# A change to a kernel

A Trainium2 kernel in raw Bass. Each change is traced through the code before it is run; then its result is given, and at the end why.

## The inputs

From the reference program:

~~~python
kernel_name = 'mk_macaron_d1_jaxref_r8_ea4a94'
~~~

The reference program's inputs, by name, type and shape:

~~~text
L0_attn_x: float32 [4, 1024, 128]
L0_attn_w_down_q: float32 [64, 128]
L0_attn_w_down_kv: float32 [64, 128]
L0_attn_w_up_q: float32 [1024, 64]
L0_attn_w_up_k: float32 [1024, 64]
L0_attn_w_up_v: float32 [1024, 64]
L0_attn_w_out: float32 [128, 1024]
L0_attn_ln_scale: float32 [128]
L0_attn_ln_bias: float32 [128]
L0_ffn_Wg: float32 [8, 128, 128]
L0_ffn_Wu: float32 [8, 128, 128]
L0_ffn_Wd: float32 [8, 128, 128]
L0_ffn_Wr: float32 [128, 8]
L0_ffn_temperature: float32 [1]
~~~

## The kernel

This version passes the check below. Parts that the changes do not touch are left out, as marked.

~~~python
from contextlib import ExitStack
import numpy as np
import concourse.bass as bass
from concourse import mybir
F32 = mybir.dt.float32
F16 = mybir.dt.float16
ALU = mybir.AluOpType
ACT = mybir.ActivationFunctionType
AX = mybir.AxisListType
B, S, D = 4, 1024, 128
H, DH = 16, 64
E, I = 8, 128
P = 128
T = B * S
NT = T // P
NQ = T // 512
TB = S // P
PAIRS = H // 2
UNITS = B * PAIRS
GROUPS = UNITS // 2
HALF = H * DH // 2
EPS = 1e-5
ZONE_LOW = float(0.5 - np.log(4.0 / 3.0))
CENTER = float(1.0 / np.e)
Z_LOW = float(np.log(ZONE_LOW / (1.0 - ZONE_LOW)))
MAX_SCALE = 64.0
def rope_tables():
    inv_freq = 1.0 / 10000.0 ** (np.arange(0, DH, 2, dtype=np.float32) / DH)
    freqs = np.outer(np.arange(S, dtype=np.float32), inv_freq)
    cos = np.concatenate([np.cos(freqs), np.cos(freqs)], -1)[:, ::2]
    sin = np.concatenate([np.sin(freqs), np.sin(freqs)], -1)[:, ::2]
    return np.stack([np.tile(cos.T[:DH // 2], (4, 1)), np.tile(sin.T[:DH // 2], (4, 1))], 1).astype(np.float32)
def up_columns(wq, wk):
    four = np.stack([np.transpose(w)[:, i::2] for w in (wq, wk) for i in range(2)], 1)
    return np.concatenate([four, four], 0)
def build(nc, x, wg, wu, wd, wr, temp, wdq, wdkv, wup_in, wuv, wo, lns, lnb, rope, out):
    with ExitStack() as ctx:
        def sb(name, shape, dt=F32):
            return ctx.enter_context(nc.sbuf_tensor(name, shape, dt))
        def sem(name):
            return ctx.enter_context(nc.semaphore(name))
        ps = ctx.enter_context(nc.psum_tensor("ps", [P, 8, 512], F32))
        xg = sb("xg", [P, B + 2, TB, D])
        xs = xg[:, 1:B + 1].rearrange("p b t d -> p (b t) d")
        ident = sb("ident", [P, P])
# ... lines 46 to 53 left out
        GT = (B + 2) * TB
        stat6 = sb("stat6", [P, GT, 6])
        m_dif = sb("mean_dif", [P, GT])
        tanh_bias = sb("tanh_bias", [P, 2])
# ... lines 58 to 62 left out
        CV = 2 * DH + 1
# ... lines 64 to 73 left out
        def carve(n, dt=F32):
            words = n if dt is F32 else n // 2
            a = area[:, area_at[0]:area_at[0] + words]
            area_at[0] += words
            assert area_at[0] <= big, area_at
            return a if dt is F32 else a.bitcast(dt)
        FFN_WORDS, RING = 9 * 1024, 4
# ... lines 81 to 92 left out
        s_wch, s_wcr = sem("wc_hi_done"), sem("wc_read")
# ... lines 94 to 99 left out
            def load_x(c):
                sp.dma_start(xs[:, 8 * c:8 * c + 8, :], x_v[:, 8 * c:8 * c + 8, :]).then_inc(s_x[c], 16)
# ... lines 102 to 111 left out
        def load_scalar(act):
            act.dma_start(rtemp[:, 0:1], temp.rearrange("(p a) -> p a", a=1).broadcast_to([P, 1])).then_inc(s_small, 16)
            for r in range(2):
                act.dma_start(wdn[:, 0, r, :], wdq).then_inc(s_small, 16)
                act.dma_start(wdn[:, 1, r, :], wdkv).then_inc(s_small, 16)
            act.dma_start(lnsb[:, 0:1], lns.rearrange("(p a) -> p a", a=1)).then_inc(s_small, 16)
            act.dma_start(lnsb[:, 1:2], lnb.rearrange("(p a) -> p a", a=1)).then_inc(s_small, 16)
            act.dma_start(st_v.rearrange("p (j r) -> p j r", j=PAIRS), wuv.rearrange("(j p) r -> p j r", p=P)).then_inc(s_small, 16)
            act.dma_start(st_o.rearrange("p (j d) -> p j d", j=PAIRS), wo.rearrange("(j p) d -> p j d", p=P)).then_inc(s_small, 16)
        def high_half(act, n):
            src, hi, _ = split[n]
            act.wait_ge(s_w[n], 16)
            nc.scalar.copy(hi, src).then_inc(s_hi, 1)
        def low_halves(pool):
            for n, (src, hi, lo) in enumerate(split):
                pool.wait_ge(s_w[n], 16)
                pool.wait_ge(s_hi, n + 1)
                nc.gpsimd.tensor_tensor(lo, src, hi, ALU.subtract).then_inc(s_lo, 1)
        def identities(pool):
            nc.gpsimd.memset(ident[:], 0.0).then_inc(s_idz, 1)
            nc.gpsimd.memset(ident16[:], 0.0).then_inc(s_idz, 1)
            pool.wait_ge(s_idz, 2)
            for m in (ident, ident16):
                nc.gpsimd.affine_select(out=m[:], in_=m[:], compare_op=ALU.not_equal, fill=1.0, base=0,
                                        pattern=[[-1, P]], channel_multiplier=1).then_inc(s_id, 1)
            pool.wait_ge(s_id, 2)
            nc.gpsimd.memset(cv_all[:, :, DH:DH + 1], 1.0).then_inc(s_c0, 1)
        def constants(v):
            nc.vector.memset(tanh_bias[:, 0:1], (0.5 - CENTER) * 0.5 / 0.1).then_inc(s_c0, 1)
            nc.vector.memset(tanh_bias[:, 1:2], (0.5 - CENTER) * 0.5 / 0.3).then_inc(s_c0, 1)
            for e in range(E):
                nc.vector.memset(rev[:, e:e + 1], float(E - e)).then_inc(s_c0, 1)
            nc.vector.memset(xg[:, 0], 0.0).then_inc(s_c0, 1)
            nc.vector.memset(xg[:, B + 1], 0.0).then_inc(s_c0, 1)
            nc.vector.memset(mm[:], 0.0).then_inc(s_mmz, 1)
        def latent_out_product(pe):
            for g in range(2):
                for hh in range(2):
                    rows = slice(64 * hh, 64 * hh + 64)
                    for j in range(4 * g, 4 * g + 4):
                        last = nc.tensor.matmul(ps[rows, 6 + g, D * (j % 4):D * (j % 4) + D], st_v[rows, DH * j:DH * j + DH],
                                                st_o[rows, D * j:D * j + D], start=True, stop=True)
                last.then_inc(s_wc, 1)
        def latent_out_high(act, g):
            act.wait_ge(s_wc, g + 1)
            nc.scalar.copy(wc_hi[:, 4 * g:4 * g + 4, :], ps[:, 6 + g, :].rearrange("p (j d) -> p j d", d=D)).then_inc(s_wch, 1)
        def latent_out_low(v, g):
            v.wait_ge(s_wch, g + 1)
            nc.vector.tensor_tensor(wc_lo[:, 4 * g:4 * g + 4, :], ps[:, 6 + g, :].rearrange("p (j d) -> p j d", d=D),
                                    wc_hi[:, 4 * g:4 * g + 4, :], ALU.subtract).then_inc(s_wcr, 1)
        def up_high(act, w):
            act.wait_ge(s_up, 16)
            nc.scalar.copy(wup[:, w, 0, :], st_up[:, w, :]).then_inc(s_uph, 1)
        def up_low(pool, n):
            pool.wait_ge(s_uph, n + 1)
            nc.gpsimd.tensor_tensor(wup[:, n, 1, :], st_up[:, n, :], wup[:, n, 0, :], ALU.subtract).then_inc(s_upl, 1)
        def inverse_root(link, v_eps, minus_half, root, tmp, result):
            i32 = mybir.dt.int32
            link(lambda: nc.vector.tensor_scalar(root.bitcast(i32), v_eps.bitcast(i32), -0.5, float(0x5F3759DF), ALU.mult, ALU.add))
            link(lambda: nc.vector.tensor_scalar(minus_half, v_eps, -0.5, None, ALU.mult), 2)
            for n in range(3):
                link(lambda: nc.vector.tensor_tensor(tmp, minus_half, root, ALU.mult))
                link(lambda: nc.vector.tensor_tensor(tmp, tmp, root, ALU.mult))
                link(lambda n=n: nc.vector.scalar_tensor_tensor(result if n == 2 else root, tmp, 1.5, root, ALU.add, ALU.mult))
        def chain(v, s, base):
            at = [0]
            def link(make, back=1):
                done = base + (at[0] + 1 - back)
                if done > 0:
                    v.wait_ge(s, done)
                make().then_inc(s, 1)
                at[0] += 1
            return link, at
# ... lines 185 to 190 left out
            def stats(n):
                xj = xg[:, g + n // TB, n % TB, :]
                at[0] += 1
                nc.vector.bn_stats(stat6[:, g * TB + n, :], xj).then_inc(s_chain, 1)
            made = []
            def do(make, back=1):
                made.append(lambda: link(make, back))
# ... lines 198 to 214 left out
            def last():
                assert at[0] == count, at
                v.wait_ge(s_chain, base + count)
                if twice:
                    nc.vector.tensor_scalar(plus1, rt, 1.0, None, ALU.add)
                nc.vector.scalar_tensor_tensor(nm, m_, -1.0, rt, ALU.mult, ALU.mult).then_inc(s_done, 1)
# ... lines 221 to 228 left out
        def clear(v, n):
            if n > 8:
                v.wait_ge(s_qz, 8)
                nc.vector.memset(qk["K2"][64:65, (n - 9) // 2, (n - 9) % 2, :], -MAX_SCALE).then_inc(s_qz, 1)
                return
            if n < 8:
                t_ = qk[("Q2", "K2")[n // 4]][:, (n // 2) % 2, n % 2, :]
            else:
                t_ = cx
            nc.vector.memset(t_, 0.0).then_inc(s_qz, 1)
# ... lines 239 to 263 left out
        def ffn(name, at):
            area_at[0] = at
            xn = carve(2 * 512).rearrange("p (s j d) -> p s j d", s=2, j=4)
            gate = carve(2 * 512).rearrange("p (s n) -> p s n", s=2)
            gw = carve(2 * 512).rearrange("p (s n) -> p s n", s=2)
            hw = carve(2 * 512).rearrange("p (s n) -> p s n", s=2)
            w_rows = carve(2 * P).rearrange("p (t n) -> p t n", t=2)
            w_by_expert = carve(TB * E).rearrange("p (e t) -> p e t", e=E)
            w_all = carve(RING * 512).rearrange("p (s n) -> p s n", s=RING)
            z, th, w, fb, oh = (carve(TB * E).rearrange("p (t e) -> p t e", e=E) for _ in range(5))
            def temporaries(p):
                bank, small = (6, ps[:, 7, 256:256 + 3 * TB]) if p == 0 and not first else (5, ps[:, 4, 8 * GT:8 * GT + 3 * TB])
                parts = ps[:, bank, :].rearrange("p (c n) -> p c n", n=TB * E)
                return (parts[:, 0:2, :], parts[:, 2:4, :], *(parts[:, c, :].rearrange("p (t e) -> p t e", e=E) for c in range(4, 8)),
                        *(small[:, TB * c:TB * c + TB] for c in range(3)))
            t01 = carve(2 * TB * E).rearrange("p (a n) -> p a n", a=2)
            r1, r2, r3, r4, r5 = (carve(TB) for _ in range(5))
            assert area_at[0] <= at + FFN_WORDS
            first = name == "f1"
            s_ch, s_rstd = sem(name + "_norm_chain"), sem(name + "_rstd")
            s_xnd = sem(name + "_xn_by_vector")
            s_xn, s_xT, s_xhi, s_xlo = (sem(name + n) for n in ("_xn", "_xT", "_xT_hi", "_xT_lo"))
            s_z, s_zr, s_th, s_tt, s_ex = (sem(name + n) for n in ("_logits", "_logits_read", "_tanh", "_tanh_dist", "_abs_tanh"))
            s_rc, s_routed = sem(name + "_route_chain"), sem(name + "_route_done")
            s_wr, s_wt = sem(name + "_w_rows"), sem(name + "_w_rows_stored")
            s_wa = [sem(f"{name}_w_on_all_{n}") for n in range(RING)]
            s_wo = sem(name + "_w_rows_out")
            w_out = nc.dram_tensor(name + "_w_rows_in_dram", (B, E, S), F32).ap()
            s_g, s_u = (sem(name + n) for n in ("_gate", "_up"))
            s_si, s_gw, s_hw = sem(name + "_silu"), sem(name + "_gate_weighted"), sem(name + "_h")
            s_dn = sem(name + "_down")
            s_y = sem(name + "_y_added")
            (g_hi, g_lo), (u_hi, u_lo) = (w_ffn[n] for n in ("wg", "wu"))
            ROUTE_LINKS, WC_AT = 25, 14
            def transposed(p, a):
                return 6 if first and p == 0 and a == 1 else 7
            def turns(body):
                for t in range(B):
                    body(t, t == B - 1)
            def sync(sp):
                o_v = out.rearrange("(n p) d -> p n d", p=P)
                def weights_to_all(i, t, k):
                    if k == 0:
                        sp.wait_ge(s_wo, 16 * (t + 1))
                    if i >= RING:
                        sp.wait_ge(s_gw, i - (RING - 1))
                    row = w_out[t, k % E, 512 * (k // E):512 * (k // E) + 512].unsqueeze(0)
                    sp.dma_start(w_all[:, i % RING, :], row.broadcast_to([P, 512])).then_inc(s_wa[i % RING], 16)
                def rows_out(t):
                    sp.wait_ge(s_wt, t + 1)
                    sp.dma_start(w_out[t].rearrange("e (n q) -> (e n) q", q=P), w_rows[0:E * TB, t % 2, :]).then_inc(s_wo, 16)
                def write_out(n0, n1, added):
                    sp.wait_ge(s_y, added)
                    sp.dma_start(o_v[:, n0:n1, :], xs[:, n0:n1, :]).then_inc(s_out, 16)
                def turn(t, last):
                    for k in range(16):
                        weights_to_all(t * 16 + k, t, k)
                        if not last and k == 15:
                            rows_out(t + 1)
                        if not first and t > 0 and k == 8:
                            write_out(TB * (t - 1), TB * t, 2 * t + 1)
                def end():
                    if first:
                        sp.wait_ge(s_rope, 16)
                    else:
                        write_out(TB * (B - 1), TB * (B - 1) + 4, 2 * B)
                        write_out(TB * (B - 1) + 4, TB * B, 2 * B + 1)
                        sp.wait_ge(s_out, (B + 1) * 16)
                start = [lambda: load_sync(sp)] if first else []
                return start + [lambda: rows_out(0)], [lambda: turns(turn), end]
            def tensor(pe):
                def transpose(p, a):
                    pe.wait_ge(s_xn, 2 * p + (a + 1))
                    if a == 1 and not (first and p == 0):
                        pe.wait_ge(s_xlo, 2 * p + 1)
                    elif p > 0:
                        pe.wait_ge(s_y, 2 * p - 1)
                    for j in range(4):
                        last = nc.tensor.transpose(ps[:, transposed(p, a), P * j:P * j + P], xn[:, a, j, :], ident[:])
                    last.then_inc(s_xT, 1)
                def router(p):
                    pe.wait_ge(s_xlo, 2 * p + 2)
                    for j in range(TB):
                        cols = bass.ds(p * S + P * j, P)
                        for k, (a, b) in enumerate(((xt_hi, wr_hi), (xt_hi, wr_lo), (xt_lo, wr_hi))):
                            last = nc.tensor.matmul(ps[:, 7, E * j:E * j + E], a[:, cols], b[:],
                                                    start=(j == 0 and k == 0), stop=(k == 2), skip_group_check=True)
                    last.then_inc(s_z, 1)
                def weight_rows(p):
                    pe.wait_ge(s_routed, p + 1)
                    if p > 0:
                        pe.wait_ge(s_y, 2 * p)
                    nc.tensor.transpose(ps[0:E * TB, 6, 0:P], w_by_expert.rearrange("p e t -> p (e t)"), ident[:]).then_inc(s_wr, 1)
                def gate_up(i, t, k):
                    e, b = k % E, k % 2
                    cols = bass.ds(t * S + 512 * (k // E), 512)
                    for w_h, w_l, bank, read, done in ((g_hi, g_lo, 0, s_si, s_g), (u_hi, u_lo, 2, s_hw, s_u)):
                        if not (t == 0 and k < 2):
                            pe.wait_ge(read, i - 1)
                        o = ps[:, bank + b, :]
                        nc.tensor.matmul(o, w_h[:, e, :], xt_hi[:, cols], start=True, stop=False)
                        nc.tensor.matmul(o, w_h[:, e, :], xt_lo[:, cols], start=False, stop=False)
                        nc.tensor.matmul(o, w_l[:, e, :], xt_hi[:, cols], start=False, stop=True).then_inc(done, 1)
                def down(i, t, k, last_turn):
                    e, b = k % E, k % 2
                    if k == 0:
                        pe.wait_ge(s_wt, t + 1)
                    if k == E:
                        if last_turn:
                            pe.wait_ge(s_y, 2 * t + 1)
                        else:
                            pe.wait_ge(s_zr, t + 2)
                    pe.wait_ge(s_hw, i + 1)
                    for j in range(4):
                        last = nc.tensor.matmul(ps[:, 6 + k // E, P * j:P * j + P], hw[:, b, P * j:P * j + P], wd32[:, e, :],
                                                start=(e == 0 and j == 0), stop=(e == E - 1), skip_group_check=True)
                    last.then_inc(s_dn, 1)
                def turn(t, last):
                    for k in range(16):
                        i = t * 16 + k
                        t2, k2 = (t, k + 2) if k < 14 else (t + 1, k - 14)
                        ahead = k < 14 or not last
                        if ahead:
                            gate_up(i + 2, t2, k2)
                        if not last and k == 5:
                            router(t + 1)
                        down(i, t, k, last)
                        if not last and k in (1, 3):
                            transpose(t + 1, (k - 1) // 2)
                        if not last and k == 11:
                            weight_rows(t + 1)
                if first:
                    def weights_ready(n):
                        pe.wait_ge(s_lo, n)
                    def product():
                        pe.wait_ge(s_small, 144)
                        pe.wait_ge(s_xlo, 2)
                        pe.wait_ge(s_zr, 1)
                        latent_out_product(pe)
                    def banks_ready():
                        pe.wait_ge(s_wcr, 2)
                        pe.wait_ge(s_w[3], 16)
                    start = [lambda: pe.sem_inc(s_dn, 2), lambda: pe.wait_ge(s_id, 2), lambda: transpose(0, 0), lambda: transpose(0, 1),
                             lambda: weights_ready(1), lambda: router(0), product, lambda: weights_ready(3), lambda: gate_up(0, 0, 0),
                             lambda: pe.wait_ge(s_wcr, 1), lambda: weight_rows(0), lambda: gate_up(1, 0, 1),
                             banks_ready]
                    return start, [lambda: turns(turn)]
                start = [lambda: transpose(0, 0), lambda: transpose(0, 1), lambda: router(0), lambda: weight_rows(0),
                         lambda: gate_up(0, 0, 0), lambda: gate_up(1, 0, 1), lambda: pe.wait_ge(s_wt, 1)]
                return start, [lambda: pe.sem_inc(s_dn, 2), lambda: turns(turn)]
            def scalar(act):
                def normed(p, a):
                    act.wait_ge(s_rstd, min(p + 1, 3) if first else 1 + p // 3)
                    if p > 0:
                        act.wait_ge(s_xT, 2 * p + (a - 1))
                    for j in range(4):
                        n = 4 * a + j
                        xj = xg[:, bass.ds(p + 1, 1), n, :].rearrange("p b d -> p (b d)")
                        at_n = bass.ds((p + 1) * TB + n, 1)
                        last = nc.scalar.activation(xn[:, a, j, :], xj, ACT.Identity, scale=rstd[:, at_n], bias=nmr[:, at_n])
                    last.then_inc(s_xn, 1)
                def hi(p, a):
                    act.wait_ge(s_xT, 2 * p + (a + 1))
                    nc.scalar.copy(xt_hi[:, bass.ds(p * S + 512 * a, 512)], ps[:, transposed(p, a), :]).then_inc(s_xhi, 1)
                def tanh_z(p):
                    act.wait_ge(s_zr, p + 1)
                    nc.scalar.activation(th, z, ACT.Tanh, scale=0.5).then_inc(s_th, 1)
                def tanh_dist(p):
                    act.wait_ge(s_th, p + 1)
                    th_ = th.rearrange("p t e -> p (t e)")
                    for m, width in enumerate((0.1, 0.3)):
                        nc.scalar.activation(t01[:, m], th_, ACT.Tanh, scale=0.5 * 0.5 / width,
                                             bias=tanh_bias[:, m:m + 1]).then_inc(s_tt, 1)
                    act.wait_ge(s_tt, 2 * p + 2)
                    nc.scalar.activation(temporaries(p)[0], t01, ACT.Abs, scale=0.5).then_inc(s_ex, 1)
                def rows(p):
                    act.wait_ge(s_wr, p + 1)
                    nc.scalar.copy(w_rows[0:E * TB, p % 2, :], ps[0:E * TB, 6, 0:P]).then_inc(s_wt, 1)
                def silu(i, t, k):
                    act.wait_ge(s_g, i + 1)
                    if i >= 2:
                        act.wait_ge(s_gw, i - 1)
                    nc.scalar.activation(gate[:, k % 2, :], ps[:, k % 2, :], ACT.Silu).then_inc(s_si, 1)
                def turn(t, last):
                    for k in range(16):
                        i = t * 16 + k
                        if not (last and k == 15):
                            silu(i + 1, *((t, k + 1) if k < 15 else (t + 1, 0)))
                        if first and k == 9:
                            up_high(act, t)
                        if not last:
                            if k in (0, 1):
                                normed(t + 1, k)
                            if k in (2, 4):
                                hi(t + 1, (k - 2) // 2)
                            if k == 6:
                                tanh_z(t + 1)
                                tanh_dist(t + 1)
                            if k == 11:
                                rows(t + 1)
                def half_normed():
                    act.wait_ge(s_xn, 1)
                    act.wait_ge(s_xnd, 1)
                    act.sem_inc(s_xn, 1)
                def tanhs():
                    tanh_z(0)
                    tanh_dist(0)
                start = [lambda: normed(0, 0), lambda: normed(0, 1), lambda: hi(0, 0), lambda: hi(0, 1)]
                if first:
                    start = [lambda: load_scalar(act)] + [start[0], half_normed, lambda: high_half(act, 0)] + start[2:] + [
                        lambda: high_half(act, 1), lambda: act.wait_ge(s_c0, 2), tanhs, lambda: high_half(act, 2),
                        lambda: latent_out_high(act, 0), lambda: latent_out_high(act, 1)]
                    return start, [lambda: rows(0), lambda: silu(0, 0, 0), lambda: turns(turn)]
                return start + [tanhs, lambda: rows(0)], [lambda: silu(0, 0, 0), lambda: turns(turn)]
            def gpsimd(pool):
                def turn(t, last):
                    for k in range(16):
                        i = t * 16 + k
                        pool.wait_ge(s_si, i + 1)
                        pool.wait_ge(s_wa[i % RING], 16 * (i // RING + 1))
                        if i >= 2:
                            pool.wait_ge(s_hw, i - 1)
                        nc.gpsimd.tensor_tensor(gw[:, k % 2, :], gate[:, k % 2, :], w_all[:, i % RING, :],
                                                ALU.mult).then_inc(s_gw, 1)
                        if first and k == 11:
                            up_low(pool, t)
                start = [lambda: identities(pool), lambda: low_halves(pool)] if first else []
                return start, [lambda: turns(turn)]
            def vector(v):
                def lo(p, a):
                    v.wait_ge(s_xhi, 2 * p + (a + 1))
                    cols = bass.ds(p * S + 512 * a, 512)
                    nc.vector.tensor_tensor(xt_lo[:, cols], ps[:, transposed(p, a), :], xt_hi[:, cols], ALU.subtract).then_inc(s_xlo, 1)
                def logits(p):
                    v.wait_ge(s_z, p + 1)
                    nc.vector.tensor_scalar(z, ps[:, 7, 0:TB * E].rearrange("p (t e) -> p t e", e=E), rtemp[:, 0:1],
                                            None, ALU.mult).then_inc(s_zr, 1)
                def wide(t):
                    return t.unsqueeze(2).broadcast_to([P, TB, E])
                def flat(t):
                    return t.rearrange("p t e -> p (t e)")
                def route(p):
# ... lines 506 to 509 left out
                    zone, fb_all = (ex[:, m].rearrange("p (t e) -> p t e", e=E) for m in range(2))
                    idx = rev[:].unsqueeze(1).broadcast_to([P, TB, E])
                    parts = []
                    def do(make, back=1):
                        parts.append(lambda: link(make, back))
# ... lines 515 to 540 left out
                    do(lambda: nc.vector.reciprocal(r7, r6))
                    def normalized():
                        assert at[0] == ROUTE_LINKS, at
                        v.wait_ge(s_rc, p * ROUTE_LINKS + ROUTE_LINKS)
                        tt(w_by_expert.rearrange("p e t -> p t e"), w, wide(r7), ALU.mult).then_inc(s_routed, 1)
                    return parts + [normalized]
                def add_y(t, a):
                    v.wait_ge(s_dn, t * 16 + (10 if a == 0 else 2))
                    xq = xg[:, bass.ds(t + (1 - a), 1), 4 * a:4 * a + 4, :].rearrange("p b t d -> p (b t) d")
                    y_ = ps[:, 6 + a, :].rearrange("p (t d) -> p t d", d=D)
                    nc.vector.scalar_tensor_tensor(xq, y_, 0.5, xq, ALU.mult, ALU.add).then_inc(s_y, 1)
                norm_at = [0]
                def turn(t, last):
                    between, after_ = ({k: [] for k in range(16)} for _ in range(2))
                    after_[1].append((lambda: add_y(t, 1)) if t > 0 else (lambda: v.sem_inc(s_y, 1)))
                    after_[9].append(lambda: add_y(t, 0))
                    if not last:
                        between[3].append(lambda: lo(t + 1, 0))
                        between[5].append(lambda: lo(t + 1, 1))
                        after_[6].append(lambda: logits(t + 1))
                        jobs = [(route(t + 1), {k: 8 for k in range(7, 11)})]
                        if t == 0:
                            jobs.append((norm(v, *((3, 2) if first else (4, 1)), s_ch, norm_at[0], s_rstd, in_psum)[0],
                                         {0: 4, 2: 4, 3: 4, 4: 4, 5: 4, 11: 5, 12: 5, 13: 5, 14: 5}))
                        for parts, n_after in jobs:
                            for k in range(16):
                                for _ in range(n_after.get(k, 0)):
                                    if parts:
                                        after_[k].append(parts.pop(0))
                            assert not parts, len(parts)
                    if first and t >= 2:
                        parts, an_at[0] = norm(v, *((1, 2) if t == 2 else (3, 1)), s_an, an_at[0], s_ann, in_psum, True)
                        parts[0] = lambda stats=parts[0]: (v.wait_ge(s_y, 2 * t + 1), stats())
                        for k in range(1, 16):
                            mine, others = [parts.pop(0) for _ in range(min(4, len(parts)))], after_[k]
                            after_[k] = []
                            if k == 1:
                                after_[k].append(others.pop(0))
                            while mine or others:
                                for some in (others, mine):
                                    if some:
                                        after_[k].append(some.pop(0))
                        assert not parts
                    if first and last:
                        for k in range(13):
                            after_[2 + k].append(lambda k=k: clear(v, k))
                    for k in range(16):
                        i, b = t * 16 + k, k % 2
                        for f in between[k]:
                            f()
                        v.wait_ge(s_gw, i + 1)
                        v.wait_ge(s_u, i + 1)
                        v.wait_ge(s_dn, i + 1)
                        nc.vector.tensor_tensor(hw[:, b, :], gw[:, b, :], ps[:, 2 + b, :], ALU.mult).then_inc(s_hw, 1)
                        for f in after_[k]:
                            f()
                def rest():
                    turns(turn)
                    add_y(B, 1)
                if not first:
                    parts, norm_at[0] = norm(v, 1, 3, s_ch, 0, s_rstd, ps[:, 6, 0:8 * GT].rearrange("p (c n) -> p c n", c=8))
                    return parts + [lambda: lo(0, 0), lambda: lo(0, 1), lambda: logits(0)] + route(0), [rest]
                def normed_here():
                    v.wait_ge(s_rstd, 1)
                    for n in range(4, TB):
                        at_n = slice(TB + n, TB + n + 1)
                        last = nc.vector.tensor_scalar(xn[:, 1, n - 4, :], xg[:, 1, n, :], rstd[:, at_n], nmr[:, at_n], ALU.mult, ALU.add)
                    last.then_inc(s_xnd, 1)
                def start():
# ... lines 610 to 620 left out
                    logits(0)
                    v.wait_ge(s_x[1], 16)
                    v.wait_ge(s_c0, 13)
                    norm_parts, norm_at[0] = norm(v, 2, 1, s_ch, at_, s_rstd, in_psum)
                    route_parts = route(0)
                    for f in norm_parts[:TB]:
                        f()
                    for n, f in enumerate(route_parts):
                        f()
                        if n == WC_AT:
                            latent_out_low(v, 0)
                    latent_out_low(v, 1)
                    for f in norm_parts[TB:]:
                        f()
                    for c in (2, 3):
                        v.wait_ge(s_x[c], 16)
                return [start], [rest]
            return sync, tensor, scalar, gpsimd, vector
        s_out = sem("out_written")
        s_an, s_ann = sem("attention_norm_chain"), sem("attention_norms")
        an_at = [0]
        with nc.Block() as block:
            sync, tensor, scalar, gpsimd, vector = ffn("f1", 0)
            @block.sync
            def _(sp):
                for part in sum(sync(sp), []):
                    part()
            @block.tensor
            def _(pe):
                for part in sum(tensor(pe), []):
                    part()
            @block.scalar
            def _(act):
                for part in sum(scalar(act), []):
                    part()
            @block.gpsimd
            def _(pool):
                for part in sum(gpsimd(pool), []):
                    part()
            @block.vector
            def _(v):
                for part in sum(vector(v), []):
                    part()
# ... lines 664 to 668 left out
        SUMS, CASTS, LOWS = {1: (6, 1), 7: (7, 0), 9: (7, 1), 15: (8, 0)}, {2: 6, 10: 7}, {3: (6, 0), 5: (6, 1), 11: (7, 0), 13: (7, 1)}
        CHUNKS = 4 * GROUPS
        STEPS = 16
        def tiles(kind, off, hd, *span):
            return [(kind, off, hd, i) for i in range(*span)]
# ... lines 674 to 687 left out
        before = [letters[c].pop(0) for c in pe_start if c in letters]
        assert not any(letters.values())
        read_before = {item: n + 1 for n, item in enumerate(before)}
        after = [("OT", -1, 0, 0), ("OT", -1, 0, 1), ("OP", -1, 0, 0), ("OP", -1, 0, 1)]
        def items(s, left):
            u = UNITS - 1 - left
            return [i for i in plan[s] if (2 * u + i[1] < CHUNKS if i[0] == "R" else i[1] <= left)]
        def read_by(item, left):
            return [i for s in range(STEPS) for i in items(s, left)].index(item) + 1
        def buffer_of(c):
            return ((c // 4) % 2, 2)[(c // 2) % 2], slice(512 * (c % 2), 512 * (c % 2) + 512)
        def rotation_read(c):
            if c < 7:
                return read_before[("R", c, 0, 1)]
            u = (c - 7) // 2
            n = len(before) + sum(len(items(s, UNITS - 1 - v)) for v in range(u) for s in range(STEPS))
            return n + read_by(("R", c - 2 * u, 0, 1), UNITS - 1 - u)
        def run_units(prologue, unit):
            prologue()
            n = len(before)
            for u in range(UNITS):
                left = UNITS - 1 - u
                unit(u, u % 2, left, n, n % 2)
                n += sum(len(items(s, left)) for s in range(STEPS))
            return n
        sync, tensor, scalar, gpsimd, vector = ffn("f2", ra_at)
        LATE_PE, LATE_ACT = {7: 2, 8: 1, 14: 1}, {6: 2, 7: 1, 8: 1, 9: 1, 14: 1}
        EARLY_DVE = {s: 1 for s in range(4, 16)}
        LATE_DVE = {1: 4, 2: 14, 3: 2, 6: 1, 8: 1, 9: 4, 10: 6, 11: 4, 12: 2, 13: 4, 14: 7}
        with nc.Block() as block:
            @block.tensor
            def _(pe):
                late, second = tensor(pe)
                def misc(item, u, k, n, par, ot_read=None):
                    kind, off, hd, i = item
# ... lines 723 to 726 left out
                    if kind == "R":
# ... lines 728 to 733 left out
                        src = (cq_t, ckv_t)[kind_][:, t0:t0 + 512]
                        nc.tensor.matmul(bank, wup[:, which, 0, j0:j0 + P], src, start=True, stop=False)
                        last = nc.tensor.matmul(bank, wup[:, which, 1, j0:j0 + P], src, start=False, stop=True)
                    elif kind == "A":
# ... lines 738 to 759 left out
                def scores(u, k, s, kk):
                    hd, qh, kt = s // 8, (s // 4) % 2, 2 * (s % 4) + kk
                    if s % 8 == 0 and kk == 0:
                        pe.wait_ge(s_mrow, (u * 2 + (hd + 2)) * 16)
                    o = ps[:, 2 * (s % 2) + kk, :]
                    keys, qs = slice(P * kt, P * kt + P), slice(512 * qh, 512 * qh + 512)
                    nc.tensor.matmul(o, qk["K1"][:, k, hd, keys], qk["Q1"][:, k, hd, qs], start=True, stop=False)
                    return nc.tensor.matmul(o, qk["K2"][:, k, hd, keys], qk["Q2"][:, k, hd, qs], start=False, stop=True)
# ... lines 768 to 788 left out
                def transposes(q):
                    pe.wait_ge(s_yn, q + 1)
                    if q >= 1:
                        pe.wait_ge(s_h32, q)
                    for j in range(4):
                        last = nc.tensor.transpose(ps[:, 0, P * j:P * j + P], yn[:, q % 2, j, :], ident[:])
                    last.then_inc(s_yT, 1)
                def latents(q):
# ... lines 797 to 799 left out
                    for k in range(2):
                        nc.tensor.matmul(ps[:, 2 + 2 * k + q % 2, :], wdn[:, k].rearrange("p r n -> p (r n)"), h32[:, q % 2, :],
                                         start=True, stop=True).then_inc(s_lat, 1)
                    if q >= 1:
                        pe.wait_ge(s_llo, 3 * q)
# ... lines 805 to 833 left out
                            def first_half(t=t, v_=v_, k_=k_, g=g):
                                pe.wait_ge(s_e16, g + 1)
                                pe.wait_ge(s_e32, g + 1)
                                scores(v_, k_, t, t % 2)
                            def second_half(t=t, v_=v_, k_=k_, g=g):
                                if t % 2:
                                    pe.wait_ge(s_pd, (g + 1) // 2)
                                scores(v_, k_, t, 1 - t % 2).then_inc(s_s, 1)
# ... lines 842 to 871 left out
            def _(v):
# ... lines 873 to 903 left out
                def context_low(item, u, par):
                    i = item[3]
                    c_ = slice(4 * i, 4 * i + 4)
                    v.wait_ge(s_oh, u * 2 + (i + 1))
                    nc.vector.tensor_tensor(cxt_lo[:, c_, :], ps[:, 6 + par, :].rearrange("p (t n) -> p t n", t=4), cxt_hi[:, c_, :],
                                            ALU.subtract).then_inc(s_mr, 1)
                def low(g, s):
                    v.wait_ge(s_ea, (g + 1) // 2)
                    v.wait_ge(s_e16, g + 1)
                    nc.vector.tensor_tensor(p_lo[:, s % 4, 0:512], ps[:, 2, :], p_hi[:, s % 4, 0:512],
                                            ALU.subtract).then_inc(s_pd, 1)
                def latents_low(q):
                    cols = slice(512 * q, 512 * q + 512)
                    for k, dst in enumerate((cq_t, ckv_t)):
                        v.wait_ge(s_lhi, 3 * q + k + 1)
                        nc.vector.tensor_tensor(dst[64:128, cols], ps[64:128, 2 + 2 * k + q % 2, :], dst[64:128, cols],
                                                ALU.subtract).then_inc(s_llo, 1)
                    v.wait_ge(s_lhi, 3 * q + 3)
                    cvt = cv_all[:, 4 * q:4 * q + 4, :]
                    both = ps[:, 1, 0:256].rearrange("p (t r) -> p t r", r=DH)
                    nc.vector.tensor_tensor(cvt[:, :, DH + 1:CV], both, cvt[:, :, 0:DH], ALU.subtract).then_inc(s_llo, 1)
# ... lines 925 to 940 left out
                def row_sums(u, grp):
                    o = ps[:, 4 + grp % 2, 0:4 * (DH + 1)].rearrange("p (t r) -> p t r", r=DH + 1)
                    v.wait_ge(s_pv, u * STEPS + (4 * grp + 4))
                    v.wait_ge(s_cx, u * 4 + (grp + 2))
                    nc.vector.reciprocal(rsum, o[:, :, DH]).then_inc(s_rs, 1)
                def context(u, grp):
                    hd, qh = grp // 2, grp % 2
                    o = ps[:, 4 + grp % 2, 0:4 * (DH + 1)].rearrange("p (t r) -> p t r", r=DH + 1)
                    v.wait_ge(s_rs, u * 4 + (grp + 1))
                    nc.vector.tensor_tensor(cx[:, 4 * qh:4 * qh + 4, DH * hd:DH * hd + DH], o[:, :, 0:DH],
                                            rsum.unsqueeze(2).broadcast_to([P, 4, DH]), ALU.mult).then_inc(s_cx, 1)
                def unit(u, k, left, n, par):
                    for s in range(STEPS):
# ... lines 954 to 992 left out
                def exps(g, s):
                    act.wait_ge(s_s, g + 1)
                    if g > 3:
                        act.wait_ge(s_pv, g - 3)
                    sc = ps[:, 2 * (s % 2):2 * (s % 2) + 2, :].rearrange("p b n -> p (b n)")
                    nc.scalar.activation(p_hi[:, s % 4, :], sc, ACT.Exp, scale=0.125).then_inc(s_e16, 1)
                    if s % 2 == 0:
                        nc.scalar.activation(p32_even[:, (s // 2) % 2, :], sc, ACT.Exp, scale=0.125).then_inc(s_e32, 1)
                    else:
                        nc.scalar.activation(p32_odd[:, (s // 2) % 2, :], ps[:, 3, :], ACT.Exp, scale=0.125).then_inc(s_e32, 1)
                        act.wait_ge(s_e16, g + 1)
                        nc.scalar.activation(ps[:, 2, :], ps[:, 2, :], ACT.Exp, scale=0.125).then_inc(s_ea, 1)
                def rot_hi(c):
                    act.wait_ge(s_rc, 2 * (c + 1))
                    group, kind = c // 4, (c // 2) % 2
                    if kind == 0 and group >= 2:
                        for done in s_sq[0] + s_sq[1]:
                            act.wait_ge(done, (group - 1) * 48)
                    if kind == 1 and group >= 1:
                        for done in s_sk[0] + s_sk[1]:
                            act.wait_ge(done, group * 48)
                    b_, h_ = buffer_of(c)
                    nc.scalar.copy(r_hi[:, b_, :, h_], rc[:, c % 2]).then_inc(s_rh, 1)
                def normed(q):
                    if q >= 2:
                        act.wait_ge(s_yT, q - 1)
                    if q == NQ - 2:
                        act.wait_ge(s_ann, 3)
                    for j in range(4):
                        n = 4 * q + j
                        last = nc.scalar.activation(yn[:, q % 2, j, :], xs[:, n, :], ACT.Identity,
                                                    scale=rr[:, TB + n:TB + n + 1], bias=nmrr[:, TB + n:TB + n + 1])
                    last.then_inc(s_yn, 1)
                def residual(q):
                    act.wait_ge(s_yn, q + 1)
                    for n in range(4 * q, 4 * q + 4):
                        nc.scalar.activation(xs[:, n, :], xs[:, n, :], ACT.Identity, scale=rstd_1[:, TB + n:TB + n + 1],
                                             bias=nmr[:, TB + n:TB + n + 1]).then_inc(s_yr, 1)
                def affine(q):
                    act.wait_ge(s_yT, q + 1)
                    if q >= 2:
                        act.wait_ge(s_lat, 3 * (q - 1))
                    nc.scalar.activation(h32[:, q % 2, :], ps[:, 0, :], ACT.Identity, scale=lnsb[:, 0:1],
                                         bias=lnsb[:, 1:2]).then_inc(s_h32, 1)
                def latents_high(q):
                    cols = slice(512 * q, 512 * q + 512)
                    for k, dst in enumerate((cq_t, ckv_t)):
                        act.wait_ge(s_lat, 3 * q + k + 1)
                        nc.scalar.copy(dst[:, cols], ps[:, 2 + 2 * k + q % 2, :]).then_inc(s_lhi, 1)
                    act.wait_ge(s_lat, 3 * q + 3)
                    both = ps[:, 1, 0:256].rearrange("p (t r) -> p t r", r=DH)
                    nc.scalar.copy(cv_all[:, 4 * q:4 * q + 4, 0:DH], both).then_inc(s_lhi, 1)
                def prologue():
                    done = dict.fromkeys("nxfhc", 0)
                    for c in act_start:
                        {"n": normed, "x": residual, "f": affine, "h": latents_high, "c": rot_hi}[c](done[c])
                        done[c] += 1
                    assert [done[c] for c in "nxfhc"] == [NQ, NQ, NQ, NQ, 6]
                    exps(0, 0)
                def unit(u, k, left, n, par):
                    for s in range(STEPS):
                        if s + 1 < STEPS or left >= 1:
                            exps(u * STEPS + (s + 1), (s + 1) % STEPS)
                        if s in CASTS and 2 * u + CASTS[s] < CHUNKS:
                            rot_hi(2 * u + CASTS[s])
                        if left == 0:
                            for _ in range(LATE_ACT.get(s, 0)):
                                late.pop(0)()
# ... lines 1061 to 1063 left out
            @block.gpsimd
            def _(pool):
                late, second = gpsimd(pool)
                def low(g, s):
                    pool.wait_ge(s_e32, g + 1)
                    pool.wait_ge(s_e16, g + 1)
                    c0, src = (512, p32_odd) if s % 2 else (0, p32_even)
                    nc.gpsimd.tensor_tensor(p_lo[:, s % 4, c0:], src[:, (s // 2) % 2, :], p_hi[:, s % 4, c0:],
                                            ALU.subtract).then_inc(s_pp, 1)
                def rot_sum(c, i):
                    pool.wait_ge(s_mr, rotation_read(c))
                    if c >= 2:
                        pool.wait_ge(s_rl, 2 * (c - 1))
                    nc.gpsimd.tensor_tensor(rc[:, c % 2, i, :], ra[:, c % 2, i, :], rb[:, c % 2, i, :],
                                            (ALU.subtract, ALU.add)[i]).then_inc(s_rc, 1)
                def rot_lo(c, i):
                    pool.wait_ge(s_rh, c + 1)
                    b_, h_ = buffer_of(c)
                    nc.gpsimd.tensor_tensor(r_lo[:, b_, i, h_], rc[:, c % 2, i, :], r_hi[:, b_, i, h_],
                                            ALU.subtract).then_inc(s_rl, 1)
                def prologue():
                    done = dict.fromkeys("so", 0)
                    for c in pool_start:
                        {"s": rot_sum, "o": rot_lo}[c](done[c] // 2, done[c] % 2)
                        done[c] += 1
                    assert [done[c] for c in "so"] == [13, 12]
                def unit(u, k, left, n, par):
                    for s in range(STEPS):
                        low(u * STEPS + s, s)
                        for table, work in ((SUMS, rot_sum), (LOWS, rot_lo)):
                            if s in table and 2 * u + table[s][0] < CHUNKS:
                                work(2 * u + table[s][0], table[s][1])
# ... lines 1096 to 1101 left out
                def stack(w, slot, hd, kind):
                    group, head = w // 2, 2 * (w % 2) + hd
                    sp.wait_ge(s_rh, 4 * group + 2 * kind + 2)
                    sp.wait_ge(s_rl, 2 * (4 * group + 2 * kind + 2))
                    b_ = buffer_of(4 * group + 2 * kind)[0]
                    hi, lo = (t[32 * head:32 * head + 32, b_].rearrange("p c n -> p (c n)") for t in (r_hi, r_lo))
                    if kind == 0:
                        moves = (("Q1", 0, hi), ("Q1", 64, lo), ("Q2", 0, hi))
                    else:
                        moves = (("K1", 0, hi), ("K1", 64, hi), ("K2", 0, lo))
                    for name_, row, src in moves:
                        sp.dma_start(qk[name_][row:row + 64, slot, hd, :], src).then_inc((s_sq, s_sk)[kind][slot][hd], 16)
                def max_row(slot, hd, read):
                    sp.wait_ge(s_mr, read)
                    sp.dma_start(qk["Q2"][64:65, slot, hd, :], mt[0:8, hd, :]).then_inc(s_mrow, 16)
                def prologue():
                    sp.sem_inc(s_mrow, 16)
                    for w in range(2):
                        for kind in range(2):
                            for hd in range(2):
                                stack(w, w, hd, kind)
                    max_row(0, 0, read_before[("M", 0, 0, 0)])
# ... lines 1124 to 1141 left out
_INS = ["x", "wg", "wu", "wd", "wr", "temp", "wdq", "wdkv", "wup", "wuv", "wo", "lns", "lnb", "rope"]
def kernel(L0_attn_x, L0_attn_w_down_q, L0_attn_w_down_kv, L0_attn_w_up_q, L0_attn_w_up_k, L0_attn_w_up_v, L0_attn_w_out,
# ... lines 1144 to 1154 left out
    for n in _INS:
        a = np.ascontiguousarray(given[n])
        arrays["in_" + n] = a
        args.append(nc.dram_tensor("in_" + n, a.shape, mybir.dt.from_np(a.dtype), kind="ExternalInput").ap())
    args.append(nc.dram_tensor("out_x", (T, D), F32, kind="ExternalOutput").ap())
# ... lines 1160 to 1163 left out
~~~

## The check

Each version is built for the chip and then run in the instruction-level simulator with its race detector on. The run must end, and the outputs must be finite and agree with the reference within bounds. A version can fail by a data race, a semaphore race, a deadlock, NaN or inf, wrong values, a read of memory that it has not written, or a refusal by the build. The simulator fills memory that was never written with NaN and refuses most reads of bytes that still belong to an earlier tile.

## Change 1, to the kernel above

~~~diff
--- before.py
+++ after.py
@@ -276,6 +276,7 @@
                 parts = ps[:, bank, :].rearrange("p (c n) -> p c n", n=TB * E)
                 return (parts[:, 0:2, :], parts[:, 2:4, :], *(parts[:, c, :].rearrange("p (t e) -> p t e", e=E) for c in range(4, 8)),
                         *(small[:, TB * c:TB * c + TB] for c in range(3)))
+            silu_warm = carve(1)
             t01 = carve(2 * TB * E).rearrange("p (a n) -> p a n", a=2)
             r1, r2, r3, r4, r5 = (carve(TB) for _ in range(5))
             assert area_at[0] <= at + FFN_WORDS
@@ -295,6 +296,9 @@
             s_y = sem(name + "_y_added")
             (g_hi, g_lo), (u_hi, u_lo) = (w_ffn[n] for n in ("wg", "wu"))
             ROUTE_LINKS, WC_AT = 25, 14
+            s_row = sem(name + "_w_row_on_all")
+            by_product = 2 if first else 0
+            row_bank = (5, 7)
             def transposed(p, a):
                 return 6 if first and p == 0 and a == 1 else 7
             def turns(body):
@@ -305,6 +309,8 @@
                 def weights_to_all(i, t, k):
                     if k == 0:
                         sp.wait_ge(s_wo, 16 * (t + 1))
+                    if i < by_product:
+                        return
                     if i >= RING:
                         sp.wait_ge(s_gw, i - (RING - 1))
                     row = w_out[t, k % E, 512 * (k // E):512 * (k // E) + 512].unsqueeze(0)
@@ -354,6 +360,14 @@
                     if p > 0:
                         pe.wait_ge(s_y, 2 * p)
                     nc.tensor.transpose(ps[0:E * TB, 6, 0:P], w_by_expert.rearrange("p e t -> p (e t)"), ident[:]).then_inc(s_wr, 1)
+                def row_on_all(k):
+                    if k == 0:
+                        pe.wait_ge(s_wt, 1)
+                    for j in range(4):
+                        one = ident[0:E * TB, TB * k + j:TB * k + j + 1].broadcast_to([E * TB, P])
+                        last = nc.tensor.matmul(ps[:, row_bank[k], P * j:P * j + P], one, w_rows[0:E * TB, 0, :],
+                                                start=(j == 0), stop=True, skip_group_check=True)
+                    last.then_inc(s_row, 1)
                 def gate_up(i, t, k):
                     e, b = k % E, k % 2
                     cols = bass.ds(t * S + 512 * (k // E), 512)
@@ -405,8 +419,8 @@
                         pe.wait_ge(s_w[3], 16)
                     start = [lambda: pe.sem_inc(s_dn, 2), lambda: pe.wait_ge(s_id, 2), lambda: transpose(0, 0), lambda: transpose(0, 1),
                              lambda: weights_ready(1), lambda: router(0), product, lambda: weights_ready(3), lambda: gate_up(0, 0, 0),
-                             lambda: pe.wait_ge(s_wcr, 1), lambda: weight_rows(0), lambda: gate_up(1, 0, 1),
-                             banks_ready]
+                             lambda: pe.wait_ge(s_wcr, 1), lambda: weight_rows(0), lambda: row_on_all(0), lambda: gate_up(1, 0, 1),
+                             banks_ready, lambda: row_on_all(1)]
                     return start, [lambda: turns(turn)]
                 start = [lambda: transpose(0, 0), lambda: transpose(0, 1), lambda: router(0), lambda: weight_rows(0),
                          lambda: gate_up(0, 0, 0), lambda: gate_up(1, 0, 1), lambda: pe.wait_ge(s_wt, 1)]
@@ -472,15 +486,20 @@
                 if first:
                     start = [lambda: load_scalar(act)] + [start[0], half_normed, lambda: high_half(act, 0)] + start[2:] + [
                         lambda: high_half(act, 1), lambda: act.wait_ge(s_c0, 2), tanhs, lambda: high_half(act, 2),
-                        lambda: latent_out_high(act, 0), lambda: latent_out_high(act, 1)]
+                        lambda: latent_out_high(act, 0), lambda: latent_out_high(act, 1),
+                        lambda: nc.scalar.activation(silu_warm, tanh_bias[:, 0:1], ACT.Silu)]
                     return start, [lambda: rows(0), lambda: silu(0, 0, 0), lambda: turns(turn)]
                 return start + [tanhs, lambda: rows(0)], [lambda: silu(0, 0, 0), lambda: turns(turn)]
             def gpsimd(pool):
                 def turn(t, last):
                     for k in range(16):
                         i = t * 16 + k
+                        if i < by_product:
+                            continue
                         pool.wait_ge(s_si, i + 1)
-                        pool.wait_ge(s_wa[i % RING], 16 * (i // RING + 1))
+                        pool.wait_ge(s_wa[i % RING], 16 * (i // RING + (0 if i % RING < by_product else 1)))
+                        if i == by_product:
+                            pool.wait_ge(s_gw, i)
                         if i >= 2:
                             pool.wait_ge(s_hw, i - 1)
                         nc.gpsimd.tensor_tensor(gw[:, k % 2, :], gate[:, k % 2, :], w_all[:, i % RING, :],
@@ -550,6 +569,14 @@
                     y_ = ps[:, 6 + a, :].rearrange("p (t d) -> p t d", d=D)
                     nc.vector.scalar_tensor_tensor(xq, y_, 0.5, xq, ALU.mult, ALU.add).then_inc(s_y, 1)
                 norm_at = [0]
+                def weighted_here(k):
+                    if k == 1:
+                        for f in second_norm:
+                            f()
+                    v.wait_ge(s_si, k + 1)
+                    v.wait_ge(s_row, k + 1)
+                    nc.vector.tensor_tensor(gw[:, k, :], gate[:, k, :], ps[:, row_bank[k], :], ALU.mult).then_inc(s_gw, 1)
+                second_norm = []
                 def turn(t, last):
                     between, after_ = ({k: [] for k in range(16)} for _ in range(2))
                     after_[1].append((lambda: add_y(t, 1)) if t > 0 else (lambda: v.sem_inc(s_y, 1)))
@@ -586,6 +613,8 @@
                             after_[2 + k].append(lambda k=k: clear(v, k))
                     for k in range(16):
                         i, b = t * 16 + k, k % 2
+                        if i < by_product:
+                            weighted_here(k)
                         for f in between[k]:
                             f()
                         v.wait_ge(s_gw, i + 1)
@@ -630,8 +659,9 @@
                         if n == WC_AT:
                             latent_out_low(v, 0)
                     latent_out_low(v, 1)
-                    for f in norm_parts[TB:]:
+                    for f in norm_parts[TB:TB + 8]:
                         f()
+                    second_norm.extend(norm_parts[TB + 8:])
                     for c in (2, 3):
                         v.wait_ge(s_x[c], 16)
                 return [start], [rest]
~~~

### Trace

1. Hunks in order.
 - `silu_warm = carve(1)` shifts `t01` and `r1..r5` by one word.
 - New semaphore `s_row`, `by_product` (2 in f1, 0 in f2), and `row_bank` = PSUM banks 5 and 7.
 - Sync skips the broadcast DMAs for i = 0, 1.
 - PE gains `row_on_all(k)`: it reads `ident` and `w_rows` slot 0, writes bank 5 or 7, and increments `s_row`. It is placed after `weight_rows(0)` and after `banks_ready`.
 - Scalar gains a warm Silu into `silu_warm`.
 - Pool skips i = 0, 1, uses a new `s_wa` threshold, and waits once on `s_gw`.
 - Vector gains `weighted_here(k)`, called at the head of iterations 0 and 1.
 - Vector's start runs only `norm_parts[TB:TB + 8]`. The rest goes to `second_norm`, run inside `weighted_here(1)`.

2. Space and the warm operand. The carves are 4·1024 + 256 + 64 + 2048 + 320 + 1 + 128 + 40 = 6953 words against `FFN_WORDS` = 9216. `silu_warm` is fp32, one column on 128 partitions, and is never read. Its input `tanh_bias[:, 0:1]` comes after scalar's `act.wait_ge(s_c0, 2)` and the `tanhs` that already read it. It adds no new dependence.

3. Is the selected row the right one? The transpose puts column e·TB + t of `w_by_expert` on partition e·8 + t. For k = 1, j = 3 the lhsT is column 11 of `ident[0:64]`, repeated 128 times. The output on every partition is `w_rows[11, 0, :]`, which is expert 1, tile 3. The old DMA took `w_out[0, 1, 0:512]`, rows 8..11, which is the same data. K is 64 on both operands, both are SBUF fp32, and N is 128. j = 0 has `start=True`, which clears the bank's bits. Parts j = 1..3 then hit clear bits and overwrite, as the Trainium skill's PSUM page states. The values are right.

4. Bank 5. `temporaries(0)` in f1 uses bank 5. `row_on_all(0)` waits `s_wt >= 1`, set by `rows(0)` after `s_wr`, which follows `s_routed >= 1`; `normalized` first waits for all 25 route links. The next writer is `tanh_dist(1)`, gated by `s_zr >= 2` from `logits(1)`. That sits after vector's k = 6, well after hw(0) waited `s_gw >= 1`. Bank 5 is ordered both ways.

5. Bank 7. Its earlier users are `router(0)` and the g = 1 latent product. `banks_ready` waits `s_wcr >= 2`, so both of vector's reads are over, and the low reads themselves wait on `s_wch`. The next writer is `transpose(1, 0)`, after `down(1)` with `pe.wait_ge(s_hw, 2)`. hw(1) waits `s_gw >= 2`, which covers the bank 7 read. Closed by that `s_hw` wait.

6. Can the new PE wait hang? PE at `row_on_all(0)` needs `rows(0)` on scalar. Before it, scalar needs `s_wc` 1 and 2 (`product`, already issued), `s_zr` and `s_w[2]`. Vector reaches `latent_out_low(1)` with no need of `s_row`. `weighted_here(0)` then needs `s_si >= 1`, and silu(0) needs `s_g >= 1` from `gate_up(0)`, before `row_on_all(0)`. Silu(1) precedes `normed(1, 0)`, the first scalar wait for `s_rstd >= 2`, so `second_norm` inside `weighted_here(1)` can finish first. No cycle appears.

7. `s_wa`, `s_gw` and DMA counts. Slot 0 receives its first DMA at i = 4; Pool waits 16·(1 + 0) = 16. Slot 2 at i = 2 waits 16·(0 + 1) = 16. Slot 1 at i = 9 waits 32, after DMAs 5 and 9. Pool at i = 2 waits `s_gw >= 2`, so vector's increments 1 and 2 come before Pool's 3. In f2 `by_product` = 0, so `i % RING < 0` is false and the old formula returns.

8. The moved norm parts, on semaphore `s_ch`. The second norm is `norm(v, 2, 1, s_ch, at_, ...)`; call its base b. Its first 8 parts are bn_stats, then 8 more run in start. The count is then b + 16 once they finish. The inverse root alone has 2 + 9 = 11 links, so several parts remain in `second_norm` although lines 198 to 214 are left out.

9. What vector issues between start and `weighted_here(1)`: turn 0, k = 0 runs `weighted_here(0)`, hw(0), then `after_[0]`. In turn 0 the jobs include `norm(v, 3, 2, s_ch, norm_at[0], ...)` with the map `{0: 4, 2: 4, 3: 4, ...}`. Four parts of the third norm therefore land in `after_[0]`. The map's 4 + 4 + 4 + 4 before k = 5 matches its 16 stats. Each one is `nc.vector.bn_stats(...).then_inc(s_chain, 1)` with no wait on the chain, and `s_chain` is the same `s_ch`.

10. Do those four increments disturb the remaining links? `link` waits `done = base + (at[0] + 1 - back)`, where `at` is the second norm's private count. It does not know of the four extra increments.
 - Part 17 (at = 16, back 1) waits b + 16: met, its real producers being complete.
 - Part 18 waits b + 17. The semaphore can already be b + 16 + 4 = b + 20 from the stats, with part 17 unfinished.
 - Part 19 waits b + 18 and likewise passes; every later wait is satisfied four links too early.
 
 In the old code all second-norm parts ran before the third norm's stats, so each count meant its own link.

11. Does anything else order parts 17 and 18? They are issued back to back in `for f in second_norm: f()`. The links form a dependent chain: `tmp = minus_half * root`, then `tmp = tmp * root`, then `(tmp + 1.5) * root`. Both write and read the small tiles at once. The Vector page of the Trainium skill says the DRAIN does not make a same-engine read-after-write safe, and that AWS's compiler treats one as needing a semaphore. `last()` is hit as well: it waits b + count, which is met while the final `rt` link is still open, then reads `rt` to form `nm` and sets `s_done`. Scalar's `normed(1, 0)` could then use an `nm` formed before the final `rt` link was done.

12. Which kind of fault? All `s_ch` increments and waits sit on the one Vector queue, so no foreign engine competes for them. What is lost is the ordering of the accesses: a read of a tile that nothing orders after its write. That is a data race on every schedule, since the threshold is off by four in program order. Finite wrong values could follow but would be met later.

13. Forecast: the matmul broadcast, the banks and the Pool thresholds hold. The deferred second-norm links share `s_ch` with four third-norm stats issued ahead of them, so their waits no longer cover their producers. The race detector should report a data race on the norm temporaries in turn 0, iteration 1.

Verdict before the run: it fails with a data race (chance of passing: 6 in 100).

### Result

The version failed with a data race.

~~~text
RaceCondition: Single-core race (core 0)
READ(ps) without proper synchronization with prior op WRITE(ps) which is DVE instruction #101, but this READ is only synchronized with DVE instructions through #97.
Prior Instruction I-2000 : DVE TensorScalarPtr wait:S[f1_norm_chain]>=43 out=[dt.float32@ps_set+2352:[[4096, 128], [1, 8]]] in=[dt.float32@ps_set+2304:[[4096, 128], [1, 8]], -0.5] op0=AluOpType.mult reverse0=False op1=AluOpType.bypass reverse1=False apply_transpose=False is_tensor_scalar_addr=False is_scalar_tensor_tensor=False is_tensor_tensor_scan=False negate_second_output=False  update:S[f1_norm_chain]++1
Current Instruction I-2002 : DVE TensorTensor wait:S[f1_norm_chain]>=45 out=[dt.float32@ps_set+2400:[[4096, 128], [1, 8]]] in=[dt.float32@ps_set+2352:[[4096, 128], [1, 8]], dt.float32@rstd_set+16:[[48, 128], [1, 8]]] op=AluOpType.mult  update:S[f1_norm_chain]++1
~~~

## Trying a fix

Steps 9 to 11 found it: four third-norm stats from `after_[0]` inflate `f1_norm_chain`, so I-2002's wait for 45 passes with DVE #101, I-2000, still open; #97 is exactly four back. Key 0 must move to 1, behind `second_norm`.

~~~diff
--- before.py
+++ after.py
@@ -589,5 +589,5 @@
                         if t == 0:
                             jobs.append((norm(v, *((3, 2) if first else (4, 1)), s_ch, norm_at[0], s_rstd, in_psum)[0],
-                                         {0: 4, 2: 4, 3: 4, 4: 4, 5: 4, 11: 5, 12: 5, 13: 5, 14: 5}))
+                                         {1: 4, 2: 4, 3: 4, 4: 4, 5: 4, 11: 5, 12: 5, 13: 5, 14: 5}))
                         for parts, n_after in jobs:
                             for k in range(16):
~~~

`after_[1]` runs after `weighted_here(1)`, so every second-norm link again counts only its own producers, and the third norm starts from the completed count. The map still holds 40 places, so `assert not parts` is untouched. In f2 four stats merely move one step later. Scalar still gets its second `s_rstd` in time. The remaining risk is a fault in the banks or `s_gw` that this race hid; the code shows none. Chance of passing: 88 in 100.

The patched version passed the check.

The pass confirms that moving the stats from key 0 to key 1 closes the race. It does not test that one-step move in f2 alone; that the moved parts are stats rests on left-out lines. The patched version was not run on a chip. It cures the fault and keeps the deferred `second_norm`. It gives up only the four third-norm stats between hw(0) and `weighted_here(1)`. "Key 0 must move to 1" is too strict: a later key would also put those stats behind `second_norm`.

## Why change 1 failed

The deciding rule is the code's own arithmetic in `link`: where every increment is 1 and nothing else orders the waiting engine after the producer, a counted wait covers its producer only if each increment that it does not count is ordered after the wait or after the increments that it counts. The four stats are ordered after neither. Before the change, the whole second norm ran in `start`, ahead of any third-norm stat, which protected these links.

A chip could be harmed too: the Trainium skill's Vector page says that the DRAIN does not make a same-engine read-after-write safe, and the satisfied wait gives no protection.

The trace in hindsight. The forecast was right, and by the right cause. Steps 9 and 10 decided it.

Step 10's "Part 18 waits b + 17" is false. Part 18 is the `minus_half` link with back 2, so it waits b + 16. The message prints 43 there, which makes b 27. It reads only `v_eps`, so it does not need part 17, and the order that step 11 asks about between the two is not the one that was lost. The first broken wait is part 19's, b + 18 = 45, as printed.

Step 5's list of the earlier users of bank 7 is incomplete: `transpose(0, 0)` writes it too. `router(0)` waits for `s_xlo` 2, which comes after the reads of that transpose, so the step's conclusion stands.

Step 9 rested partly on left-out lines of `norm` (that its first parts are the stats); the instruction numbers fit that reading. Step 11's remark on `last()` is arithmetically sound but not shown by the message; in the patched version no third-norm stat comes before that wait. The pass supports, in the simulator, the matmul broadcast, banks 5 and 7, the shifted `s_wa` thresholds and the deferral of `second_norm`, all of which the patched version keeps.

To carry over. When part of a counted semaphore chain is deferred past other code, list every increment of that same semaphore now issued in between, and recompute each deferred wait, including those with `back` above 1, against the new order.
